# A change to a kernel

A Trainium2 kernel in Tile for eight cores. Each change is traced through the code before it is run; then its result is given, and at the end why.

## The inputs

From the reference program:

~~~python
kernel_name = 'mk_adaln_d1_jaxref_r8_b2a806'
~~~

The reference program's inputs, by name, type and shape, before any split over the cores:

~~~text
L0_attn_hidden_states: bfloat16 [2, 512, 512]
L0_attn_Wq: bfloat16 [512, 4096]
L0_attn_bq: bfloat16 [4096]
L0_attn_Wk: bfloat16 [512, 1024]
L0_attn_bk: bfloat16 [1024]
L0_attn_Wv: bfloat16 [512, 1024]
L0_attn_bv: bfloat16 [1024]
L0_attn_Wo: bfloat16 [4096, 512]
L0_attn_bo: bfloat16 [512]
L0_ffn_gate_w: bfloat16 [8, 512]
L0_ffn_base_w: bfloat16 [512, 512]
L0_ffn_base_b: bfloat16 [512]
L0_ffn_lora_A: bfloat16 [8, 16, 512]
L0_ffn_lora_B: bfloat16 [8, 512, 16]
L0_c: bfloat16 [2, 512]
L0_wmod: bfloat16 [512, 3072]
~~~

## The kernel

This version passes the check below.

~~~python
import contextlib
import numpy as np
import ml_dtypes
import concourse.bass as bass
import concourse.tile as tile
from concourse import mybir
from concourse.libnrt import (
    PhysicalAddress,
    get_dma_mask_from_physical,
    logical_to_physical_core_id,
)
BF = mybir.dt.bfloat16
F32 = mybir.dt.float32
ACTF = mybir.ActivationFunctionType
ALU = mybir.AluOpType
AX = mybir.AxisListType
ENG = mybir.EngineType
EPS = 1e-5
NH = 8
QS = 128.0 ** -0.5
BIG = 3.0e38
def input_shard_spec():
    hd = ("core_b", "hbm")
    return {
        "L0_attn_hidden_states": ("core_a", None, None),
        "L0_c": ("core_a", None),
        "L0_attn_Wq": (None, hd),
        "L0_attn_bq": (hd,),
        "L0_attn_Wk": (None, hd),
        "L0_attn_bk": (hd,),
        "L0_attn_Wv": (None, hd),
        "L0_attn_bv": (hd,),
        "L0_attn_Wo": (hd, None),
    }
def _tables():
    half = 64
    inv = 1.0 / 10000.0 ** (np.arange(half, dtype=np.float32) / half)
    ang = np.arange(512, dtype=np.float32)[None, :] * inv[:, None].astype(np.float32)
    c, s = np.cos(ang), np.sin(ang)
    bf = ml_dtypes.bfloat16
    ident = np.eye(128, dtype=np.float32)
    mask = np.where(np.arange(128)[None, :] <= np.arange(128)[:, None], 0.0, 1e30)
    cs = np.concatenate([np.concatenate([c, c]), np.concatenate([s, -s])], axis=1)
    mk = np.concatenate([np.zeros((128, 384)), mask], axis=1)
    return ident.astype(bf), cs.astype(bf), mk.astype(bf)
def kernel(tc, ins, outs):
    nc = tc.nc
    x, out = ins["L0_attn_hidden_states"], outs[0]
    ident_np, cs_np, mask_np = _tables()
    ident_d = nc.inline_tensor(ident_np, name="ident_d")
    cs_d = nc.inline_tensor(cs_np, name="cs_d")
    mask_d = nc.inline_tensor(mask_np, name="mask_d")
    with contextlib.ExitStack() as st:
        cst = st.enter_context(tc.sbuf_pool(name="cst", bufs=1))
        wk = st.enter_context(tc.sbuf_pool(name="wk", bufs=3))
        pw = st.enter_context(tc.sbuf_pool(name="pw", bufs=4))
        sm = st.enter_context(tc.sbuf_pool(name="sm", bufs=4))
        pss = st.enter_context(tc.psum_pool(name="pss", bufs=3))
        pst = st.enter_context(tc.psum_pool(name="pst", bufs=2))
        psa = st.enter_context(tc.psum_pool(name="psa", bufs=1))
        cpb = psa.tile([128, 512], F32, name="cpb")
        acc = [psa.tile([128, 2, 256], F32, name=f"acc{n}") for n in range(2)]
        def tp_half():
            return pst.tile([128, 512], BF, name="tp")
        pid = nc.sync.partition_id()
        xt = cst.tile([128, 4, 512], BF, name="xt")
        xi = x[0].rearrange("(i p) d -> p i d", p=128)
        c_rows = cst.tile([4, 128], BF, name="c_rows")
        ident = cst.tile([128, 128], BF, name="ident")
        wm1 = cst.tile([128, 2, 4, 2, 256], BF, name="wm1")
        cs = cst.tile([128, 1024], BF, name="cs")
        maskt = cst.tile([128, 512], BF, name="maskt")
        wkt = cst.tile([128, 4, 256], BF, name="wkt")
        wqt = cst.tile([128, 4, 1024], BF, name="wqt")
        wvt = cst.tile([128, 4, 256], BF, name="wvt")
        b_rows = cst.tile([20, 128], BF, name="b_rows")
        wmod_v = ins["L0_wmod"].rearrange("(k p) n -> p k n", p=128)
        wq_v = ins["L0_attn_Wq"].rearrange("(k p) n -> p k n", p=128)
        nc.sync.dma_start(out=xt[:, 0, :], in_=xi[:, 0])
        nc.scalar.dma_start(out=c_rows[:], in_=ins["L0_c"][0].rearrange("(k p) -> k p", p=128))
        nc.scalar.dma_start(out=ident[:], in_=ident_d[:, :])
        nc.sync.dma_start(out=xt[:, 1, :], in_=xi[:, 1])
        nc.sync.dma_start(out=xt[:, 2:4, :], in_=xi[:, 2:4])
        nc.scalar.dma_start(out=wm1[:, 0, :, 0], in_=wmod_v[:, :, 0:256])
        nc.scalar.dma_start(out=wm1[:, 0, :, 1], in_=wmod_v[:, :, 512:768])
        nc.sync.dma_start(out=wm1[:, 1, :, 0], in_=wmod_v[:, :, 256:512])
        nc.sync.dma_start(out=wm1[:, 1, :, 1], in_=wmod_v[:, :, 768:1024])
        nc.sync.dma_start(out=wkt[:], in_=ins["L0_attn_Wk"].rearrange("(k p) n -> p k n", p=128))
        nc.sync.dma_start(out=wqt[:, :, 0:256], in_=wq_v[:, :, 0:256])
        nc.sync.dma_start(out=cs[:], in_=cs_d[:, :])
        nc.sync.dma_start(out=wvt[:], in_=ins["L0_attn_Wv"].rearrange("(k p) n -> p k n", p=128))
        for name, lo, n in (("L0_attn_bq", 0, 8), ("L0_attn_bk", 8, 2), ("L0_attn_bv", 10, 2),
                            ("L0_attn_bo", 12, 4), ("L0_ffn_base_b", 16, 4)):
            nc.gpsimd.dma_start(out=b_rows[lo:lo + n, :], in_=ins[name].rearrange("(k p) -> k p", p=128))
        nc.gpsimd.dma_start(out=maskt[:], in_=mask_d[:, :])
        nc.sync.dma_start(out=wqt[:, :, 256:1024], in_=wq_v[:, :, 256:1024])
        wm2 = cst.tile([128, 4, 2048], BF, name="wm2")
        nc.sync.dma_start(out=wm2[:], in_=wmod_v[:, :, 1024:3072])
        wot = cst.tile([128, 8, 512], BF, name="wot")
        nc.sync.dma_start(out=wot[:], in_=ins["L0_attn_Wo"].rearrange("(h p) n -> p h n", p=128))
        bw = cst.tile([128, 4, 512], BF, name="bw")
        nc.sync.dma_start(out=bw[:], in_=ins["L0_ffn_base_w"].rearrange("(o p) d -> p o d", p=128))
        la = cst.tile([128, 512], BF, name="la")
        nc.sync.dma_start(out=la[:], in_=ins["L0_ffn_lora_A"].rearrange("e r d -> (e r) d"))
        gw = cst.tile([8, 512], BF, name="gw")
        nc.sync.dma_start(out=gw[:], in_=ins["L0_ffn_gate_w"][:, :])
        lb = cst.tile([128, 4, 8, 16], BF, name="lb")
        for o in range(4):
            nc.sync.dma_start(out=lb[:, o], in_=ins["L0_ffn_lora_B"].rearrange("e (o p) r -> p o e r", p=128)[:, o])
        xo = cst.tile([64, 2, 512], BF, name="xo")
        for g in range(2):
            nc.sync.dma_start(out=xo[:, g, :],
                              in_=x[0, bass.ds((pid % 4) * 64 + (256 if g == 0 else 0), 64), :])
        C, S = cs[:, 0:512], cs[:, 512:1024]
        epst = cst.tile([128, 1], F32, name="epst")
        nc.vector.memset(epst[:], EPS)
        oneb = cst.tile([128, 128], BF, name="oneb")
        nc.vector.memset(oneb[:], 1.0 / 512.0)
        nc.scalar.preload_act_table_set("natural_log_exp_and_others")
        tx = [cst.tile([128, 4, 4, 64], BF, name=f"tx{g}") for g in range(2)]
        rx = [cst.tile([128, 4, 4, 64], BF, name=f"rx{g}") for g in range(2)]
        ysend = [cst.tile([64, 512], BF, name=f"ysend{g}") for g in range(2)]
        yall = [cst.tile([64, 8, 512], BF, name=f"yall{g}") for g in range(2)]
        ms = tc.manual_schedule()
        ms.__enter__()
        mv = cst.tile([128, 4, 2], F32, name="mv")
        rs = cst.tile([128, 4], F32, name="rs")
        silT = cst.tile([128, 4], BF, name="silT")
        xn = cst.tile([128, 4, 512], BF, name="xn")
        hT = cst.tile([128, 4, 512], BF, name="hT")
        def stats(i):
            stt = sm.tile([128, 6], F32, name="stt")
            nc.vector.bn_stats(stt[:], xt[:, i, :])
            nc.vector.bn_aggr(mv[:, i, :], stt[:])
        def rstd(i):
            nc.scalar.activation(rs[:, i:i + 2], mv[:, i:i + 2, 1], ACTF.Ln, bias=epst[:])
            nc.scalar.activation(rs[:, i:i + 2], rs[:, i:i + 2], ACTF.Exp, scale=-0.5)
        def norm(i):
            nc.vector.tensor_scalar(xn[:, i, :], xt[:, i, :], mv[:, i, 0:1], rs[:, i:i + 1],
                                    ALU.subtract, ALU.mult)
        def warm(n):
            for _ in range(n):
                nc.tensor.matmul(cpb[:, 0:128], lhsT=oneb[:], rhs=oneb[:], start=True, stop=True)
        hps = [pss.tile([128, 2, 512], BF, name="ps") for _ in range(2)]
        def xtrans(i):
            for k in range(4):
                nc.tensor.transpose(hps[k % 2][:, k // 2, i * 128:(i + 1) * 128],
                                    xn[:, i, k * 128:(k + 1) * 128], ident[:])
        warm(30)
        cT = tp_half()
        nc.tensor.transpose(cT[:, 0:4], c_rows[:], ident[0:4, 0:4])
        warm(16)
        e_c = sm.tile([128, 4], F32, name="e_c")
        nmr = cst.tile([128, 1], F32, name="nmr")
        nc.scalar.activation(e_c[:], cT[:, 0:4], ACTF.Exp, scale=-1.0)
        stats(0)
        stats(1)
        rstd(0)
        stats(2)
        stats(3)
        rstd(2)
        nc.vector.tensor_scalar_add(e_c[:], e_c[:], 1.0)
        nc.vector.reciprocal(e_c[:], e_c[:])
        nc.vector.tensor_tensor(silT[:], cT[:, 0:4], e_c[:], ALU.mult)
        norm(0)
        nc.vector.scalar_tensor_tensor(nmr[:], mv[:, 2, 0:1], -1.0, rs[:, 2:3], ALU.mult, ALU.mult)
        nc.scalar.activation(xn[:, 2, :], xt[:, 2, :], ACTF.Identity, bias=nmr[:], scale=rs[:, 2:3])
        norm(1)
        norm(3)
        warm(8)
        sac = cst.tile([128, 2, 2, 2], F32, name="sac")
        mods = [pss.tile([128, 4], F32, name="ps"), pst.tile([128, 4], F32, name="tp")]
        def mod1(f):
            for j in range(4):
                for k in range(4):
                    nc.tensor.matmul(mods[f][:, j:j + 1],
                                     lhsT=wm1[:, f, k, j // 2, (j % 2) * 128:(j % 2 + 1) * 128],
                                     rhs=silT[:, k:k + 1], start=(k == 0), stop=(k == 3))
            nc.vector.tensor_copy(sac[:, f, 0], mods[f][:, 0:2])
            nc.vector.tensor_scalar_add(sac[:, f, 1], mods[f][:, 2:4], 1.0)
        def hT_dve(k):
            nc.vector.tensor_scalar(hT[:, k, :], hps[k % 2][:, k // 2, :], sac[:, k // 2, 1, k % 2:k % 2 + 1],
                                    sac[:, k // 2, 0, k % 2:k % 2 + 1], ALU.mult, ALU.add)
        def hT_act(k):
            nc.scalar.activation(hT[:, k, :], hps[k % 2][:, k // 2, :], ACTF.Identity,
                                 bias=sac[:, k // 2, 0, k % 2:k % 2 + 1], scale=sac[:, k // 2, 1, k % 2:k % 2 + 1])
        xtrans(0)
        mod1(0)
        xtrans(1)
        xtrans(3)
        xtrans(2)
        hT_dve(0)
        hT_act(1)
        mod1(1)
        hT_dve(2)
        hT_act(3)
        bp = tp_half()
        nc.tensor.transpose(bp[:, 0:20], b_rows[:], ident[0:20, 0:20])
        bT = cst.tile([128, 20], F32, name="bT")
        nc.vector.tensor_copy(bT[:], bp[:, 0:20])
        bqs = cst.tile([128, 8], F32, name="bqs")
        nc.vector.tensor_scalar_mul(bqs[:], bT[:, 0:8], -QS)
        region = [ms]
        def manual(*engines):
            if region:
                region.pop().__exit__(None, None, None)
            if engines:
                region.append(tc.manual_schedule(engines=set(engines)))
                region[0].__enter__()
        kr = cst.tile([128, 2, 512], BF, name="kr")
        qr = cst.tile([128, NH, 512], BF, name="qr")
        vt = cst.tile([128, 4, 2, 128], BF, name="vt")
        class Rope:
            def __init__(self, dst, ps, bias, scale):
                self.dst, self.ps, self.bias, self.scale = dst, ps, bias, scale
                self.tiles()
            def tiles(self, pool=None):
                self.qb, self.t1, self.t2 = [(pool or wk).tile([128, 512], BF, name=n + "0" * bool(pool))
                                             for n in ("qb", "t1", "t2")]
            def evac(self):
                nc.scalar.activation(self.qb[:], self.ps, ACTF.Identity, bias=self.bias, scale=self.scale)
            def cos(self, e, c=slice(0, 512)):
                e.tensor_tensor(self.t1[:, c], self.qb[:, c], C[:, c], ALU.mult)
            def sin(self, c=slice(0, 512)):
                for d, o in (slice(0, 64), slice(64, 128)), (slice(64, 128), slice(0, 64)):
                    nc.vector.tensor_tensor(self.t2[d, c], self.qb[o, c], S[o, c], ALU.mult)
            def add(self, e, c=slice(0, 512)):
                e.tensor_tensor(self.dst[:, c], self.t1[:, c], self.t2[:, c], ALU.add)
            def steps(self):
                def first():
                    self.evac()
                    self.cos(nc.gpsimd)
                def second():
                    self.sin()
                    self.add(nc.gpsimd)
                return [first, second]
        def proj(wt, col, pool):
            ps = pool.tile([128, 512], F32, name="ps" if pool is pss else "tp")
            for k in range(4):
                nc.tensor.matmul(ps[:], lhsT=wt[:, k, col:col + 128], rhs=hT[:, k, :],
                                 start=(k == 0), stop=(k == 3))
            return ps
        def proj_k(g, pool=pss):
            ps = proj(wkt, g * 128, pool)
            return Rope(kr[:, g, :], ps[:], bT[:, 8 + g:9 + g], 1.0)
        def proj_q(h, pool=pss):
            ps = proj(wqt, h * 128, pool)
            return Rope(qr[:, h, :], ps[:], bqs[:, h:h + 1], -QS)
        def proj_v(i2, pool=pss):
            ps = pool.tile([128, 512], F32, name="ps" if pool is pss else "tp")
            for i in (2 * i2, 2 * i2 + 1):
                for k in range(4):
                    nc.tensor.matmul(ps[:, (i % 2) * 256:(i % 2 + 1) * 256],
                                     lhsT=hT[:, k, i * 128:(i + 1) * 128], rhs=wvt[:, k, :],
                                     start=(k == 0), stop=(k == 3))
            def evac():
                nc.scalar.copy(vt[:, 2 * i2:2 * i2 + 2, :, :], ps[:].rearrange("p (i g n) -> p i g n", i=2, g=2))
            return [evac]
        mdx = cst.tile([128, 16], F32, name="mdx")
        gabo = cst.tile([128, 4], F32, name="gabo")
        gbb = cst.tile([128, 4], F32, name="gbb")
        bwT = cst.tile([128, 4, 512], BF, name="bwT")
        lgT = cst.tile([128, 4, 136], BF, name="lgT")
        lbT = cst.tile([128, 512], BF, name="lbT")
        gbv = cst.tile([128, 4], F32, name="gbv")
        cbs = cst.tile([128, 4, 33], BF, name="cbs")
        nc.gpsimd.memset(cbs[:], 0.0)
        one1 = cst.tile([33, 128], BF, name="one1")
        nc.gpsimd.memset(one1[:], 1.0)
        rowb = cst.tile([33, 512], BF, name="rowb")
        rowg = cst.tile([33, 136], BF, name="rowg")
        ga2 = cst.tile([64, 136], F32, name="ga2")
        mp = cpb[:, 272:288]
        def mod2_mm(part):
            for j in range(part * 4, part * 4 + 4):
                for k in range(4):
                    nc.tensor.matmul(mp[:, j:j + 1], lhsT=wm2[:, k, j * 128:(j + 1) * 128],
                                     rhs=silT[:, k:k + 1], start=(k == 0), stop=(k == 3))
        m2 = cst.tile([128, 16], F32, name="m2")
        gbd = cst.tile([128, 4, 128], BF, name="gbd")
        def mod2():
            sg = sm.tile([128, 16], F32, name="sg")
            ab = sm.tile([128, 16], F32, name="ab")
            e = nc.gpsimd
            e.tensor_scalar(sg[:], m2[:], 0.0, 0.5, ALU.is_ge, ALU.subtract)
            e.tensor_tensor(ab[:], sg[:], m2[:], ALU.mult)
            e.tensor_scalar(ab[:], ab[:], 0.125, 4.0, ALU.max, ALU.mult)
            e.tensor_tensor(mdx[:], ab[:], sg[:], ALU.mult)
            e.tensor_copy(mdx[:, 4:8], m2[:, 4:8])
            e.tensor_scalar_add(mdx[:, 8:12], m2[:, 8:12], 1.0)
            for o in range(4):
                e.tensor_tensor(gbd[:, o, :], ident[:], mdx[:, 12 + o:13 + o].broadcast_to([128, 128]), ALU.mult)
            e.tensor_copy(cbs[:, :, 0], mdx[:, 8:12])
            e.tensor_copy(cbs[:, :, 32], mdx[:, 4:8])
            e.tensor_tensor(gabo[:], mdx[:, 0:4], bT[:, 12:16], ALU.mult)
            e.tensor_tensor(gbb[:], mdx[:, 12:16], bT[:, 16:20], ALU.mult)
        later = []
        def const_bw(k, copy):
            tp = pst.tile([128, 512], F32, name="tp")
            for o in range(4):
                nc.tensor.matmul(tp[:, o * 128:(o + 1) * 128], lhsT=bw[:, o, k * 128:(k + 1) * 128],
                                 rhs=gbd[:, o, :], start=(o == 0), stop=(o == 3))
            later.append(lambda: copy(bwT[:, k, :], tp[:]))
        def const_lora():
            tp = pst.tile([128, 544], BF, name="tp")
            for k in range(4):
                nc.tensor.transpose(tp[:, k * 128:(k + 1) * 128], la[:, k * 128:(k + 1) * 128], ident[:])
                nc.tensor.transpose(tp[:, 512 + k * 8:520 + k * 8], gw[:, k * 128:(k + 1) * 128], ident[0:8, 0:8])
            def rest():
                nc.vector.tensor_copy(lgT[:, :, 0:128], tp[:, 0:512].rearrange("p (k e) -> p k e", k=4))
                nc.vector.tensor_copy(lgT[:, :, 128:136], tp[:, 512:544].rearrange("p (k e) -> p k e", k=4))
            later.append(rest)
        def const_lb():
            tp = pst.tile([128, 512], F32, name="tp")
            for o in range(4):
                nc.tensor.matmul(tp[:, o * 128:(o + 1) * 128], lhsT=lb[:, o].rearrange("p e r -> p (e r)"),
                                 rhs=gbd[:, o, :], start=(o == 0), stop=(o == 3))
            later.append(lambda: nc.scalar.mul(lbT[:], tp[:], 2.0))
        def const_rowg():
            tp = pst.tile([128, 136], F32, name="tp")
            for k in range(4):
                nc.tensor.matmul(tp[0:33, :], lhsT=cbs[:, k, :], rhs=lgT[:, k, :], start=(k == 0), stop=(k == 3))
            later.append(lambda: nc.vector.tensor_copy(rowg[:], tp[0:33, :]))
        def const_rowb():
            tp = pst.tile([128, 512], F32, name="tp")
            for k in range(4):
                nc.tensor.matmul(tp[0:33, :], lhsT=cbs[:, k, :], rhs=bwT[:, k, :], start=(k == 0), stop=(k == 3))
            later.append(lambda: nc.vector.tensor_copy(rowb[:], tp[0:33, :]))
        def const_rep():
            tp = pst.tile([128, 144], F32, name="tp")
            nc.tensor.matmul(tp[0:64, 0:136], lhsT=one1[32:33, 0:64], rhs=rowg[32:33, :], start=True, stop=True)
            for o in range(4):
                nc.tensor.matmul(tp[:, 136 + o:137 + o], lhsT=rowb[32:33, o * 128:(o + 1) * 128],
                                 rhs=one1[32:33, 0:1], start=True, stop=True)
            def rest():
                nc.vector.tensor_copy(ga2[:], tp[0:64, 0:136])
                nc.vector.tensor_tensor(gbv[:], tp[:, 136:140], gbb[:], ALU.add)
            later.append(rest)
        class Unit:
            def __init__(self, h, tiles, grp):
                self.h, self.tiles, self.grp = h, tiles, grp
            def scores(self):
                h, g = self.h, self.h // 4
                n = len(self.tiles)
                self.off = [0] * n
                for a in range(1, n):
                    self.off[a] = self.off[a - 1] + (self.tiles[a - 1] + 1) * 128
                self.tot = self.off[-1] + (self.tiles[-1] + 1) * 128
                self.nm = sm.tile([128, 2], F32, name="nm")
                self.sl = sm.tile([128, 2], F32, name="sl")
                self.pr = pw.tile([128, 512], BF, name="pr")
                self.sp = pss.tile([128, 512], F32, name="ps")
                for a, i in enumerate(self.tiles):
                    L = (i + 1) * 128
                    nc.tensor.matmul(self.sp[:, self.off[a]:self.off[a] + L],
                                     lhsT=qr[:, h, i * 128:(i + 1) * 128], rhs=kr[:, g, 0:L],
                                     start=True, stop=True)
            def rowmax(self, a):
                L = (self.tiles[a] + 1) * 128
                s = self.sp[:, self.off[a]:self.off[a] + L]
                nc.vector.tensor_tensor_reduce(s, s, maskt[:, 512 - L:512], 1.0, BIG, ALU.add, ALU.min,
                                               self.nm[:, a:a + 1])
            def exp(self):
                for a, i in enumerate(self.tiles):
                    p = slice(self.off[a], self.off[a] + (i + 1) * 128)
                    nc.scalar.activation(self.pr[:, p], self.sp[:, p], ACTF.Exp, scale=-1.0,
                                         bias=self.nm[:, a:a + 1], accum_out=self.sl[:, a:a + 1])
            def recip(self):
                n = len(self.tiles)
                nc.vector.reciprocal(self.sl[:, 0:n], self.sl[:, 0:n])
            def norm(self):
                for a, i in enumerate(self.tiles):
                    p = self.pr[:, self.off[a]:self.off[a] + (i + 1) * 128]
                    if i == 0:
                        nc.gpsimd.tensor_tensor(p, p, self.sl[:, a:a + 1].broadcast_to([128, (i + 1) * 128]), ALU.mult)
                    else:
                        nc.vector.tensor_scalar_mul(p, p, self.sl[:, a:a + 1])
            def transp_mm(self):
                self.tp = pst.tile([128, 512], BF, name="tp")
                self.pt = pw.tile([128, 512], BF, name="pt")
                at = [0, 1, 2, 3] if len(self.tiles) == 1 else [1, 2, 0]
                for j in range(self.tot // 128):
                    nc.tensor.transpose(self.tp[:, at[j] * 128:(at[j] + 1) * 128],
                                        self.pr[:, j * 128:(j + 1) * 128], ident[:])
            def transp_evac(self, act=False):
                copy = nc.scalar.copy if act else nc.vector.tensor_copy
                copy(self.pt[:, 0:self.tot], self.tp[:, 0:self.tot])
            def pv(self, extra=False):
                h, g = self.h, self.h // 4
                self.cp = cpb[:, 0:256] if not extra else pss.tile([128, 256], F32, name="ps")[:]
                if len(self.tiles) == 1:
                    i = self.tiles[0]
                    for j in range(i + 1):
                        nc.tensor.matmul(self.cp[:, (i % 2) * 128:(i % 2 + 1) * 128], lhsT=vt[:, j, g, :],
                                         rhs=self.pt[:, j * 128:(j + 1) * 128], start=(j == 0), stop=(j == i))
                else:
                    nc.tensor.matmul(self.cp, lhsT=vt[:, 0, g, :], rhs=self.pt[:, 0:256], start=True, stop=False)
                    nc.tensor.matmul(self.cp[:, 128:256], lhsT=vt[:, 1, g, :], rhs=self.pt[:, 256:384],
                                     start=False, stop=True)
        ctx = {}
        def ctx_evac(u):
            g = u.h // 4
            c = wk.tile([128, 256], BF, name="ctx")
            nc.scalar.activation(c[:], u.cp, ACTF.Identity, bias=bT[:, 10 + g:11 + g])
            ctx[u.h] = c
        def wo(h):
            for n in range(4):
                nc.tensor.matmul(acc[n // 2][:, n % 2, :], lhsT=wot[:, h, n * 128:(n + 1) * 128], rhs=ctx[h][:],
                                 start=(h == 0 and n % 2 == 0), stop=(h == NH - 1 and n % 2 == 1))
        def acc_evac(g):
            for n in range(4):
                src = acc[n // 2][:, n % 2, :].rearrange("p (j t) -> p j t", j=4)
                if n < 2:
                    nc.scalar.activation(tx[g][:, :, n, :], src, ACTF.Copy, scale=mdx[:, n:n + 1])
                else:
                    nc.vector.tensor_scalar_mul(tx[g][:, :, n, :], src, mdx[:, n:n + 1])
        with tc.collective(replica_groups=[list(range(8))], sems=5,
                           shared_outs=[r[:] for r in rx] + [y[:] for y in yall]) as cc:
            def arms():
                for arm in tc.SwitchCoreId([ENG.Pool]):
                    chip = arm.logical - arm.logical % 8
                    yield arm, arm.logical % 8, [
                        logical_to_physical_core_id(chip + r, arm.node_id_4) for r in range(8)]
            def dst_of(arm, phys, ap, sem):
                pa = PhysicalAddress.from_phys(phys, node_id=arm.node_id_4)
                return bass.Dst(ap, rid=pa.rid, pnc=pa.pnc, write_sem=sem.sem)
            def exchange(g):
                for arm, me, phys in arms():
                    b, s = me // 4, me % 4
                    cc.remote_dma_fused([
                        bass.RemoteDMATransfer(
                            dma_engine_mask=0xF << (4 * (s ^ j)), src=tx[g][:, j],
                            dst=dst_of(arm, phys[4 * b + j], rx[g][:, s], cc.sems[g]))
                        for j in range(4)])
                cc.wait_inc(cc.sems[g], 16, acquire=[rx[g][:]])
            def y_sem(g, me):
                return cc.sems[2 + g + (me >= 4 and g)]
            def send_y(g):
                for arm, me, phys in arms():
                    if me:
                        cc.remote_dma_fused([bass.RemoteDMATransfer(
                            dma_engine_mask=get_dma_mask_from_physical(phys[me], phys[0]), src=ysend[g][:],
                            dst=dst_of(arm, phys[0], yall[g][:, me], y_sem(g, me)))])
            def wait_y(g, ranks=range(1, 8)):
                for arm, me, phys in arms():
                    if not me:
                        cc.wait_inc(y_sem(g, ranks[0]), sum(
                            get_dma_mask_from_physical(phys[r], phys[0]).bit_count() for r in ranks),
                            acquire=[yall[g][:, ranks[0]:ranks[-1] + 1]])
            def chain(g):
                xp = pst.tile([128, 4, 64], F32, name="tp")
                for k in range(4):
                    nc.tensor.matmul(xp[:, k, :], lhsT=xo[:, g, k * 128:(k + 1) * 128], rhs=ident[0:64, 0:64],
                                     start=(k == 0), stop=False)
                for s in range(4):
                    nc.tensor.matmul(xp[:].rearrange("p k t -> p (k t)"), lhsT=ident[:],
                                     rhs=rx[g][:, s].rearrange("p k t -> p (k t)"), start=False, stop=(s == 3))
                def bck(ap):
                    return ap.rearrange("p (k o) -> p k o", o=1).broadcast_to([128, 4, 64])
                x1 = sm.tile([128, 4, 64], BF, name="x1")
                nc.vector.tensor_tensor(x1[:], xp[:], bck(gabo[:]), ALU.add)
                sq = sm.tile([128, 4, 64], BF, name="sq")
                nc.vector.tensor_tensor(sq[:], x1[:], x1[:], ALU.mult)
                x1s = sm.tile([128, 4, 64], BF, name="x1s")
                nc.vector.tensor_tensor(x1s[:], x1[:], bck(mdx[:, 8:12]), ALU.mult)
                x1c = sm.tile([128, 4, 64], BF, name="x1c")
                nc.gpsimd.tensor_tensor(x1c[:], x1[:], bck(gbv[:]), ALU.add)
                yield
                stp = pst.tile([128, 128], F32, name="tp")
                for k in range(4):
                    nc.tensor.matmul(stp[0:64, 0:1], lhsT=x1[:, k, :], rhs=oneb[:, 0:1], start=(k == 0), stop=(k == 3))
                for k in range(4):
                    nc.tensor.matmul(stp[0:1, 64:128], lhsT=oneb[:, 0:1], rhs=x1[:, k, :],
                                     start=(k == 0), stop=(k == 3))
                for k in range(4):
                    nc.tensor.matmul(stp[0:64, 1:2], lhsT=sq[:, k, :], rhs=oneb[:, 0:1], start=(k == 0), stop=(k == 3))
                rp = pss.tile([64, 512], F32, name="ps")
                for k in range(4):
                    nc.tensor.matmul(rp[:, k * 128:(k + 1) * 128], lhsT=x1c[:, k, :], rhs=ident[:],
                                     start=(k == 0), stop=(k == 3))
                nm = sm.tile([64, 1], F32, name="nm_")
                nc.vector.tensor_scalar_mul(nm[:], stp[0:64, 0:1], -1.0)
                epm = sm.tile([64, 1], F32, name="epm")
                nc.vector.tensor_scalar(epm[:], stp[0:64, 0:1], nm[:], EPS, ALU.mult, ALU.add)
                rstd = sm.tile([64, 1], F32, name="rstd")
                nc.scalar.activation(rstd[:], stp[0:64, 1:2], ACTF.Ln, bias=epm[:])
                nc.scalar.activation(rstd[:], rstd[:], ACTF.Exp, scale=-0.5)
                nmr_ = sm.tile([1, 64], BF, name="nmr_")
                nc.vector.tensor_scalar_mul(nmr_[:], stp[0:1, 64:128], -1.0)
                rr = sm.tile([64, 512], F32, name="rr")
                nc.scalar.copy(rr[:], rp[:])
                yield
                gp = pss.tile([128, 136], F32, name="ps")
                for k in range(4):
                    nc.tensor.matmul(gp[0:64, :], lhsT=x1s[:, k, :], rhs=lgT[:, k, :], start=(k == 0), stop=False)
                nc.tensor.matmul(gp[0:64, :], lhsT=nmr_[:], rhs=rowg[0:1, :], start=False, stop=True)
                yb = pss.tile([64, 512], F32, name="ps")
                yield
                for k in range(4):
                    nc.tensor.matmul(yb[:], lhsT=x1s[:, k, :], rhs=bwT[:, k, :], start=(k == 0), stop=False)
                nc.tensor.matmul(yb[:], lhsT=nmr_[:], rhs=rowb[0:1, :], start=False, stop=True)
                lg = sm.tile([64, 8], F32, name="lg")
                nc.vector.scalar_tensor_tensor(lg[:], gp[0:64, 128:136], rstd[:], ga2[:, 128:136], ALU.mult, ALU.add)
                low = sm.tile([64, 128], F32, name="low")
                nc.vector.scalar_tensor_tensor(low[:], gp[0:64, 0:128], rstd[:], ga2[:, 0:128], ALU.mult, ALU.add)
                m8 = sm.tile([64, 8], F32, name="m8")
                nc.vector.max(m8[:], lg[:])
                nm1 = sm.tile([64, 1], F32, name="nm1")
                nc.vector.tensor_scalar_mul(nm1[:], m8[:, 0:1], -1.0)
                ex = sm.tile([64, 8], F32, name="ex")
                nc.scalar.activation(ex[:], lg[:], ACTF.Exp, bias=nm1[:])
                def bcr(ap):
                    return ap.rearrange("p (e o) -> p e o", o=1).broadcast_to([64, 8, 16])
                ml = sm.tile([64, 8, 16], F32, name="ml")
                nc.vector.scalar_tensor_tensor(ml[:], bcr(lg[:]), m8[:, 1:2], low[:].rearrange("p (e r) -> p e r", e=8),
                                               ALU.is_ge, ALU.mult)
                lw = sm.tile([64, 8, 16], BF, name="lw")
                nc.vector.tensor_tensor(lw[:], ml[:], bcr(ex[:]), ALU.mult)
                yield
                tp = tp_half()
                nc.tensor.transpose(tp[:, 0:64], lw[:].rearrange("p e r -> p (e r)"), ident[0:64, 0:64])
                lwT = sm.tile([128, 64], BF, name="lwT")
                nc.scalar.copy(lwT[:], tp[:, 0:64])
                wg = sm.tile([64, 8], F32, name="wg")
                ws = sm.tile([64, 1], F32, name="ws")
                nc.vector.scalar_tensor_tensor(wg[:], lg[:], m8[:, 1:2], ex[:], ALU.is_ge, ALU.mult, accum_out=ws[:])
                rb = sm.tile([64, 512], F32, name="rb")
                nc.vector.scalar_tensor_tensor(rb[:], yb[:], rstd[:], rr[:], ALU.mult, ALU.add)
                nc.vector.reciprocal(ws[:], ws[:])
                yield
                yl = pss.tile([64, 512], F32, name="ps")
                nc.tensor.matmul(yl[:], lhsT=lwT[:], rhs=lbT[:], start=True, stop=True)
                nc.vector.scalar_tensor_tensor(ysend[g][:], yl[:], ws[:], rb[:], ALU.mult, ALU.add)
                send_y(g)
            adds = []
            def flush():
                for f in list(adds):
                    f.pop(0)()
                    if not f:
                        adds.remove(f)
            ua = [Unit(h, [i], 0) for h in range(NH) for i in (3, 2)]
            ub = [Unit(h, [1, 0], 1) for h in range(NH)]
            units = ua + ub
            NU = len(units)
            ua = [Unit(h, [i], 0) for h in range(NH) for i in (3, 2)]
            ub = [Unit(h, [1, 0], 1) for h in range(NH)]
            units = ua + ub
            NU = len(units)
            lo, hi = slice(0, 256), slice(256, 512)
            k0 = proj_k(0)
            k0.evac()
            k0.cos(nc.vector)
            k0.sin()
            q0 = proj_q(0)
            q0.tiles(cst)
            q0.evac()
            q0.cos(nc.vector, hi)
            k0.add(nc.vector)
            q0.sin(hi)
            q1 = proj_q(1)
            q1.evac()
            q1.cos(nc.gpsimd)
            q0.add(nc.vector, hi)
            v0 = proj_v(0, pst)
            units[0].scores()
            q1.sin()
            q1.add(nc.gpsimd)
            v0[0]()
            def q0_low():
                q0.cos(nc.gpsimd, lo)
                q0.sin(lo)
                q0.add(nc.gpsimd, lo)
            def consts(t):
                if t == 9:
                    const_lora()
                if 13 <= t < 17:
                    const_bw(t - 13, nc.vector.tensor_copy if t % 2 else nc.scalar.copy)
                if t == 17:
                    const_lb()
                if t == 18:
                    const_rowg()
                if t == 20:
                    const_rowb()
                if t == 22:
                    const_rep()
            def last_of_head(t):
                return 0 <= t < NU and units[t].tiles[0] != 3
            def pv(t, extra=False):
                if 0 <= t < NU:
                    units[t].pv(extra)
                    if last_of_head(t):
                        ctx_evac(units[t])
            def wo_of(t):
                if last_of_head(t):
                    u = units[t]
                    wo(u.h)
                    if u.h == NH - 1:
                        acc_evac(u.grp)
                        exchange(u.grp)
            def loop(t):
                if t + 1 < NU:
                    units[t + 1].scores()
                pv(t - 4)
                if 2 <= t:
                    units[t - 2].transp_mm()
                if t in (1, 3):
                    adds.append(proj_v(1, pst) if t == 1 else proj_k(1, pst).steps())
                if t % 2 == 0 and t // 2 + 2 < NH:
                    adds.append(proj_q(t // 2 + 2, pss if t else pst).steps())
                if t == 13:
                    adds.append([q0_low])
                olds = later[:]
                del later[:]
                consts(t)
                units[t].rowmax(0)
                if 1 <= t:
                    units[t - 1].recip()
                if len(units[t].tiles) == 2:
                    units[t].rowmax(1)
                units[t].exp()
                for f in olds:
                    f()
                if 1 <= t:
                    units[t - 1].norm()
                if 2 <= t:
                    units[t - 2].transp_evac(units[t - 2].tiles == ([2] if t < 10 else [3]))
                flush()
                wo_of(t - 5)
                for part in {4: (0,), 5: (1, 2), 6: (3,)}.get(t, ()):
                    mod2_mm(part)
                if t == 6:
                    later.append(lambda: nc.vector.tensor_copy(m2[:], mp))
                if t == 11:
                    mod2()
            for t in range(NU):
                loop(t)
            manual(ENG.PE, ENG.Pool)
            ch = [chain(0), chain(1)]
            units[23].recip()
            while later:
                later.pop(0)()
            units[23].norm()
            pv(20)
            units[22].transp_mm()
            units[22].transp_evac()
            next(ch[0])
            pv(21, True)
            wo_of(19)
            wo_of(20)
            units[23].transp_mm()
            units[23].transp_evac()
            next(ch[0])
            pv(22)
            wo_of(21)
            pv(23, True)
            next(ch[0])
            wo_of(22)
            wo_of(23)
            next(ch[0])
            next(ch[0])
            warm(4)
            next(ch[0], None)
            manual(ENG.PE, ENG.Pool, ENG.DVE, ENG.Activation)
            warm(4)
            next(ch[1])
            warm(4)
            next(ch[1])
            wait_y(0)
            for _ in ch[1]:
                pass
            wait_y(1, range(1, 4))
            wait_y(1, range(4, 8))
        manual()
        ov = out.rearrange("b (g s p) d -> g p b s d", g=2, p=64)
        for arm in tc.SwitchCoreId([ENG.SP, ENG.Activation]):
            if arm.logical % 8 == 0:
                for g in range(2):
                    o = ov[1 - g]
                    nc.sync.dma_start(out=o[:, 0, 0], in_=ysend[g][:])
                    (nc.scalar if g else nc.sync).dma_start(out=o[:, 0, 1:4], in_=yall[g][:, 1:4])
                    nc.sync.dma_start(out=o[:, 1], in_=yall[g][:, 4:8])
~~~

## The check

Each version is built for the chip and then run in the instruction-level simulator with its race detector on. The run must end, and the outputs must be finite and agree with the reference within bounds. A version can fail by a data race, a semaphore race, a deadlock, NaN or inf, wrong values, a read of memory that it has not written, or a refusal by the build. The simulator fills memory that was never written with NaN and refuses most reads of bytes that still belong to an earlier tile. Tile gives a tile its slot at its first write; tiles of one tag take their slots in the order in which the code first writes them, while other ready work may be reordered; a deadlock over slots is found when the kernel is built.

## Change 1, to the kernel above

~~~diff
--- before.py
+++ after.py
@@ -226,13 +226,13 @@
                     nc.vector.tensor_tensor(self.t2[d, c], self.qb[o, c], S[o, c], ALU.mult)
             def add(self, e, c=slice(0, 512)):
                 e.tensor_tensor(self.dst[:, c], self.t1[:, c], self.t2[:, c], ALU.add)
-            def steps(self):
+            def steps(self, fast=False):
                 def first():
                     self.evac()
                     self.cos(nc.gpsimd)
                 def second():
                     self.sin()
-                    self.add(nc.gpsimd)
+                    self.add(nc.vector if fast else nc.gpsimd)
                 return [first, second]
         def proj(wt, col, pool):
             ps = pool.tile([128, 512], F32, name="ps" if pool is pss else "tp")
@@ -278,22 +278,31 @@
                                      rhs=silT[:, k:k + 1], start=(k == 0), stop=(k == 3))
         m2 = cst.tile([128, 16], F32, name="m2")
         gbd = cst.tile([128, 4, 128], BF, name="gbd")
-        def mod2():
-            sg = sm.tile([128, 16], F32, name="sg")
-            ab = sm.tile([128, 16], F32, name="ab")
-            e = nc.gpsimd
-            e.tensor_scalar(sg[:], m2[:], 0.0, 0.5, ALU.is_ge, ALU.subtract)
-            e.tensor_tensor(ab[:], sg[:], m2[:], ALU.mult)
-            e.tensor_scalar(ab[:], ab[:], 0.125, 4.0, ALU.max, ALU.mult)
-            e.tensor_tensor(mdx[:], ab[:], sg[:], ALU.mult)
-            e.tensor_copy(mdx[:, 4:8], m2[:, 4:8])
-            e.tensor_scalar_add(mdx[:, 8:12], m2[:, 8:12], 1.0)
-            for o in range(4):
-                e.tensor_tensor(gbd[:, o, :], ident[:], mdx[:, 12 + o:13 + o].broadcast_to([128, 128]), ALU.mult)
-            e.tensor_copy(cbs[:, :, 0], mdx[:, 8:12])
-            e.tensor_copy(cbs[:, :, 32], mdx[:, 4:8])
-            e.tensor_tensor(gabo[:], mdx[:, 0:4], bT[:, 12:16], ALU.mult)
-            e.tensor_tensor(gbb[:], mdx[:, 12:16], bT[:, 16:20], ALU.mult)
+        sg = cst.tile([128, 16], F32, name="sg")
+        ab = cst.tile([128, 16], F32, name="ab")
+        def mod2(part):
+            e = nc.vector
+            if part == 0:
+                e.tensor_copy(m2[:], mp)
+            if part == 1:
+                e.tensor_scalar(sg[:], m2[:], 0.0, 0.5, ALU.is_ge, ALU.subtract)
+            if part == 2:
+                e.tensor_tensor(ab[:], sg[:], m2[:], ALU.mult)
+            if part == 3:
+                e.tensor_scalar(ab[:], ab[:], 0.125, 4.0, ALU.max, ALU.mult)
+            if part == 4:
+                e.tensor_tensor(mdx[:], ab[:], sg[:], ALU.mult)
+            if part in (5, 6):
+                for o in (2 * part - 10, 2 * part - 9):
+                    e.tensor_scalar_mul(gbd[:, o, :], ident[:], mdx[:, 12 + o:13 + o])
+            if part == 7:
+                e = nc.gpsimd
+                e.tensor_tensor(gabo[:], mdx[:, 0:4], bT[:, 12:16], ALU.mult)
+                e.tensor_tensor(gbb[:], mdx[:, 12:16], bT[:, 16:20], ALU.mult)
+                e.tensor_copy(mdx[:, 4:8], m2[:, 4:8])
+                e.tensor_scalar_add(mdx[:, 8:12], m2[:, 8:12], 1.0)
+                e.tensor_copy(cbs[:, :, 0], mdx[:, 8:12])
+                e.tensor_copy(cbs[:, :, 32], mdx[:, 4:8])
         later = []
         def const_bw(k, copy):
             tp = pst.tile([128, 512], F32, name="tp")
@@ -606,7 +615,7 @@
                 if t in (1, 3):
                     adds.append(proj_v(1, pst) if t == 1 else proj_k(1, pst).steps())
                 if t % 2 == 0 and t // 2 + 2 < NH:
-                    adds.append(proj_q(t // 2 + 2, pss if t else pst).steps())
+                    adds.append(proj_q(t // 2 + 2, pss if t else pst).steps(t == 10))
                 if t == 13:
                     adds.append([q0_low])
                 olds = later[:]
@@ -628,10 +637,8 @@
                 wo_of(t - 5)
                 for part in {4: (0,), 5: (1, 2), 6: (3,)}.get(t, ()):
                     mod2_mm(part)
-                if t == 6:
-                    later.append(lambda: nc.vector.tensor_copy(m2[:], mp))
-                if t == 11:
-                    mod2()
+                if 6 <= t < 14:
+                    later.append(lambda: mod2(t - 6))
             for t in range(NU):
                 loop(t)
             manual(ENG.PE, ENG.Pool)
~~~

### Trace

1. The hunks, in order.
   - `steps(self, fast=False)`: the Rope's last add goes to VectorE when `fast`. It touches `t1`, `t2` and `qr`/`kr`.
   - `mod2` becomes `mod2(part)`, with eight parts. Parts 0–6 use VectorE and part 7 uses GpSimd. It touches `m2`, `sg`, `ab`, `mdx`, `gbd`, `gabo`, `gbb`, `cbs`, and `mp` inside the PSUM tile `cpb`.
   - `sg` and `ab` move from pool `sm` (bufs=4) to `cst` (bufs=1), both `[128, 16]` F32.
   - `proj_q(...).steps(t == 10)`: only the head started at t = 10 gets `fast`.
   - In `loop`, the t == 6 append of the `m2` copy and the t == 11 direct call `mod2()` go. In their place: `if 6 <= t < 14: later.append(lambda: mod2(t - 6))`.
   - No semaphore count, collective or PSUM tag changes.

2. The `fast` add. At t = 10, `t // 2 + 2` = 7, so it is head 7, the last projected. `second` runs `self.sin()` on VectorE, then `self.add(nc.vector)`. `t1` was written by GpSimd in `first`, `t2` by VectorE. All operands are bf16 SBUF tiles over 128 partitions starting at partition 0, so both inputs share a start quadrant.
   - Is head 7 rotated before it is scored? `flush()` runs `first` in loop(10) and `second` in loop(11). Units go (head, 3), (head, 2), so head 7's first unit is index 14, and its scores come from `units[t + 1].scores()` in loop(13). The write in loop(11) precedes that.

3. `sg` and `ab` in `cst`. Each is 64 bytes per partition before padding, while four-slot tags leave `sm`. Growth is negative or tiny, so no sum is needed. Each has one writer (part 1, part 2), part 3 updates `ab` in place, and part 4 reads both. The names are defined before `mod2` is called.

4. Does `lambda: mod2(t - 6)` capture the wrong t? The name `t` is the parameter of `def loop(t)`, so every call has its own binding, and nothing in the call rebinds it. The lambda made in loop(6) calls `mod2(0)`, the one from loop(9) calls `mod2(3)`, and the one from loop(13) calls `mod2(7)`. The late-binding worry closes on `def loop(t):`.

5. When do the parts run? In loop(t) the order is `olds = later[:]`, `del later[:]`, `consts(t)`, then rowmax and exp, then `for f in olds: f()`, and near the end the append. So a part appended in loop(t) executes in loop(t + 1), after that trip's `consts`:
   - part 0: appended in 6, run in 7
   - part 1: run in 8
   - part 2: run in 9
   - part 3: run in 10
   - part 4: run in 11
   - part 5: run in 12
   - part 6: run in 13
   - part 7: run in 14

6. Part 0 reads `mp = cpb[:, 272:288]`. `mod2_mm` writes columns 0–3 at t = 4, 4–11 at t = 5 and 12–15 at t = 6, all before loop(7). The `m2` copy therefore falls in the same trip as the removed lambda put it. `pv(t - 4)` writes only columns 0:256 of `cpb`, and Tile orders the accesses of that one tile.

7. `mdx`. Part 4 in loop(11) writes all 16 columns. Parts 5 and 6 read columns 12–15 as per-partition F32 scalars, and `ident` is bf16 SBUF; VectorE takes a `[P, 1]` scalar at its own dtype by the Trainium skill's VectorE page. Operands are legal. Part 7 reads columns 0–3 and 12–15, then overwrites 4–11 from `m2`, so `gabo` and `gbb` see the right values.

8. `gbd`, whose readers start early. `for o in (2 * part - 10, 2 * part - 9)` gives o = 0, 1 for part 5 and o = 2, 3 for part 6. By step 5, `gbd[:, 0:2]` is written in loop(12) and `gbd[:, 2:4]` in loop(13), in the `olds` pass.
   - First reader: `if 13 <= t < 17: const_bw(t - 13, ...)` in `consts(13)`. Inside, `for o in range(4)` issues matmuls with `rhs=gbd[:, o, :]` for o = 0, 1, 2, 3 directly; only the evacuation is deferred to `later`.
   - Is `consts(13)` before or after part 6? The part-6 lambda is in `olds` of loop(13), and `for f in olds` stands below `consts(t)` and below `units[t].exp()`. The o = 2 and o = 3 matmuls are thus traced before the two `tensor_scalar_mul` instructions that write those halves.

9. Could anything else have filled those bytes? `gbd = cst.tile([128, 4, 128], BF, name="gbd")` has no memset; the memsets are on `cbs`, `one1`, `epst` and `oneb`. The only writers of `gbd` are parts 5 and 6. In the removed code the four o products were all issued in loop(11), two trips before the first reader, and that margin is gone.
   - Could Tile hold the read until the write? Dependencies follow traced order: a read traced first followed by a write is a WAR edge, so the VectorE write is held behind the matmul, not the reverse. Reordering cannot legally swap them, and this section lies in `tc.manual_schedule()`, entered as `ms` and closed only by `manual(ENG.PE, ENG.Pool)` after the loop. The read of 2 × 128 bf16 columns per partition meets bytes never written, on every schedule.

10. Later readers. `const_bw(1..3)` run in loops 14–16, after part 6, so they see all four blocks. `const_lb` at t = 17 reads the full `gbd`. `const_rowg` at t = 18 and `const_rowb` at t = 20 read `cbs`, written by part 7 in loop(14). The chains read `gabo` and `mdx` much later. Only k = 0 is hit: `bwT[:, 0, :]` would take NaN in columns 256:512 and carry it into `yb`, hence into the outputs, if the simulator went on.

11. Weighing. One fault is certain: `const_bw(0)` in loop(13) reads `gbd[:, 2:4, :]` before any write. It comes before any output, so the reading of unwritten memory is met first; NaN downstream is its consequence. No race arises, since Tile orders the accesses it sees, only in the wrong direction for the data. The forecast is a failure as a read of memory never written, with NaN surfacing as the nearest alternative.

Verdict before the run: it reads memory that it has not written, or goes out of bounds (chance of passing: 3 in 100).

### Result

The version read memory that it had not written, or went out of bounds.

~~~text
concourse.bass_interp.WorkerFailure: Worker process crashed during simulation: 1 (exit code 1), 2 (exit code 1), 3 (exit code 1), 4 (exit code 1), 5 (exit code 1), 6 (exit code 1), 7 (exit code 1), 8 (exit code 1)
Worker 1 raised RuntimeError: Attempt to read data for sbuf tensor gbd_356 (id: 63) accessed memory that's uninitialized
(The other workers' errors are in this exception's `raised`, and on stderr.)
~~~

## Trying a fix

Step 8 found it. The message's `gbd_356` is `gbd`, likely its `gbd[:, 2:4]` half; 356 and id 63 are only labels. Part 6 must be traced before `consts(13)`. Calling each part at the end of its trip supplies that and keeps one part per trip.

~~~diff
--- before.py
+++ after.py
@@ -639,5 +639,5 @@
                     mod2_mm(part)
                 if 6 <= t < 14:
-                    later.append(lambda: mod2(t - 6))
+                    mod2(t - 6)
             for t in range(NU):
                 loop(t)
~~~

Parts 5 and 6 now run at the end of loops 11 and 12, so all of `gbd` precedes `consts(13)`. Part 0 moves to the end of loop 6, still below `mod2_mm(3)`, and part 7 to loop 13, before the `cbs` reader at t = 18. No tile, slot or count changes. VectorE waits for those matmuls earlier, but only on instructions traced before it, so no cycle forms. A second hidden fault is the small remaining risk. Chance of passing: 94 in 100.

The patched version passed the check.

The run confirms that all four `gbd` blocks are now written before their first reader; the patched version was not run on a chip. It cures the fault and keeps eight parts, one per trip. What it gives up is the deferral: the copy from `mp` now follows `mod2_mm(3)` within `loop(6)`, so VectorE's later work queues behind those matmuls. By the code, writing all four blocks in part 5, still deferred to `loop(12)`, would also put them before `consts(13)`; that variant was not run.

## Why change 1 failed

The deciding rule is that bytes must be written, in traced order, before their first read: Tile orders a read traced first ahead of the later write and cannot supply the missing data. It comes from the check's rule on unwritten memory and the order of the code. Before the change, the direct call `mod2()` in `loop(11)` protected the reader.

A chip would be harmed: the matmul would use leftover SBUF bytes for `bwT[:, 0, 256:512]`, which feeds `yb`. Not run on a chip.

The trace in hindsight. The forecast was right, with the real cause. Steps 8 and 9 decided it, on the schedule that step 5 recounts correctly.

The message gives the tensor but not the reading instruction; by the code `const_bw(0)` is its first reader. The failing run fits step 9's claim that Tile does not hold the read back for the later write, and the patched version passed once the order was reversed. Step 10's NaN downstream was not reached.

To carry over. When a block of work is split into parts that run from a deferred list, compute for each part the trip and the place within the trip where it executes, and compare the last writer with the first reader, which may stand above the list's drain in the same trip.
